# A change to a kernel

A Trainium2 kernel in raw Bass. Each change is traced through the code before it is run; then its result is given, and at the end why.

## The inputs

From the reference program:

~~~python
kernel_name = 'mk_seq_preln_d1_jaxref_r8_5d7cf7'
~~~

The reference program's inputs, by name, type and shape:

~~~text
L0_attn_hidden_states: float32 [32, 256, 128]
L0_attn_Wq: float32 [128, 128]
L0_attn_Wk: float32 [128, 128]
L0_attn_Wv: float32 [128, 128]
L0_attn_Wg: float32 [128, 128]
L0_attn_Wo: float32 [128, 128]
L0_attn_lepe_w: float32 [128, 1, 5]
L0_attn_lepe_b: float32 [128]
L0_ffn_kernel: bfloat16 [128, 128]
L0_ffn_input_scale: float32 [1]
L0_ffn_kernel_scale: float32 [1]
L0_ffn_bias: bfloat16 [128]
~~~

## The kernel

This version passes the check below. Parts that the changes do not touch are left out, as marked.

~~~python
from collections import namedtuple
from contextlib import ExitStack
import concourse.bass as bass
from concourse import mybir
P = 128
D = 128
B, S = 32, 256
H, DK = 8, 16
HALF = DK // 2
TAPS = 5
EPS = 1e-5
ROPE_BASE = 10000.0
TPB = S // P
BPU = 2
TPU = TPB * BPU
U = B // BPU
W = TPU * P
DEN = H
NW = D + DEN
LAG = 4
UNROLL = 4
F32 = mybir.dt.float32
# ... lines 23 to 25 left out
ALU = mybir.AluOpType
ACT = mybir.ActivationFunctionType
Unit = namedtuple("Unit", "n r")
def unit(step, back):
    return Unit(step.n - back, (step.r - back) % UNROLL)
def live(u):
    return not isinstance(u.n, int) or 0 <= u.n < U
def begun(u, back):
    return not isinstance(u.n, int) or u.n >= back
def count(u, back=0):
    n = u.n - back
    return min(n, U - 1) + 1 if isinstance(n, int) else n + 1
def run_steps(eng, step):
    for t in range(UNROLL):
        step(Unit(t, t % UNROLL))
    with eng.Fori(UNROLL, U, UNROLL) as i:
        for k in range(UNROLL):
            step(Unit(i + k, k))
    for t in range(U, U + LAG):
        step(Unit(t, t % UNROLL))
def build(nc, x, wq, wk, wv, wg, wo, lepe_w, lepe_b, ffn_w, s_in, s_k, ffn_b,
          cos_c, sin_c, ident_c, mask_c, hmask_c, sel_c, vrow_c, out):
    ctx = ExitStack()
    with ctx:
        def sb(name, shape, dt=F32):
            return ctx.enter_context(nc.sbuf_tensor(name, shape, dt))
        def ps(name, shape):
            return ctx.enter_context(nc.psum_tensor(name, shape, F32))
        def sem(name):
            return ctx.enter_context(nc.semaphore(name))
# ... lines 56 to 68 left out
        conv_w = sb("conv_w", [P, TAPS])
# ... lines 70 to 79 left out
        qr = sb("qr", [P, W])
        qn = sb("qn", [P, W])
        minus_half = sb("minus_half", [P, TPU])
        minus_one = sb("minus_one", [P, TPU])
        eps = sb("eps", [P, TPU])
        xs = sb("xs", [P, UNROLL, TPU, D])
        st1 = sb("st1", [P, 2, TPU, 6])
        mv1 = sb("mv1", [P, 2, TPU, 2])
        nm1 = sb("nm1", [P, 2, TPU])
        ve1 = sb("ve1", [P, 2, TPU])
        rs1 = sb("rs1", [P, 2, TPU])
        nmr1 = sb("nmr1", [P, 2, TPU])
        h = sb("h", [P, 2, TPU, D])
        hT = sb("hT", [P, 2, W])
        rc = sb("rc", [P, BPU, TPB, 2, D])
        rs = sb("rs", [P, BPU, TPB, 2, D])
        qk = sb("qk", [P, 2, BPU, 2, TPB * 2, D // 2])
        gv = sb("gv", [P, UNROLL, TPU, 2 * D + 1])
        qT = sb("qT", [P, 2, W])
        vT = sb("vT", [P, 2, BPU, S])
# ... lines 100 to 102 left out
        vrow = sb("vrow", [3 * BPU, 2, NW], BF16)
        kvs = sb("kvs", [P, 2, BPU, NW])
        acc = sb("acc", [P, 2, BPU, S])
        rden = sb("rden", [P, TPU, H])
        t1 = sb("t1", [P, TPU, D])
        t2 = sb("t2", [P, 2, TPU, D])
        o = sb("o", [P, 2, TPU, D])
        oT = sb("oT", [P, 2, W])
        x2 = sb("x2", [P, 2, TPU, D])
        st2 = sb("st2", [P, 2, TPU, 6])
        mv2 = sb("mv2", [P, 2, TPU, 2])
        nm2 = sb("nm2", [P, 2, TPU])
        ve2 = sb("ve2", [P, 2, TPU])
        rs2 = sb("rs2", [P, 2, TPU])
        nmr2 = sb("nmr2", [P, 2, TPU])
# ... lines 118 to 136 left out
        x_in = [sem(f"x_in{r}") for r in range(UNROLL)]
# ... lines 138 to 144 left out
        const_set = sem("const_set")
        stats1_done = sem("stats1_done")
        aggr1_done = sem("aggr1_done")
        nm1_done = sem("nm1_done")
        pow1_done = sem("pow1_done")
        rstd1_done = sem("rstd1_done")
        h_done = sem("h_done")
        hT_filled = sem("hT_filled")
        hT_done = sem("hT_done")
# ... lines 154 to 156 left out
        rope_done = [sem(f"rope_done{j}") for j in range(BPU)]
        qk_done = [sem(f"qk_done{j}") for j in range(BPU)]
        vT_filled = sem("vT_filled")
        vT_done = sem("vT_done")
        tap0_done = sem("tap0_done")
        conv_done = [sem(f"conv_done{j}") for j in range(TAPS - 1)]
        vsp1 = sem("vsp1")
        vsp2 = sem("vsp2")
        vsp_done = sem("vsp_done")
        vrow_filled = sem("vrow_filled")
        vrow_done = sem("vrow_done")
        qT_filled = sem("qT_filled")
        qT_done = sem("qT_done")
        kv_filled = sem("kv_filled")
        kvs_done = sem("kvs_done")
        num_filled = sem("num_filled")
# ... lines 173 to 177 left out
        oT_filled = sem("oT_filled")
        oT_done = sem("oT_done")
        proj_filled = sem("proj_filled")
        x2_done = sem("x2_done")
        stats2_done = sem("stats2_done")
        aggr2_done = sem("aggr2_done")
        nm2_done = sem("nm2_done")
        pow2_done = sem("pow2_done")
        rstd2_done = sem("rstd2_done")
        h2_done = sem("h2_done")
        h2T_filled = sem("h2T_filled")
        q8_done = sem("q8_done")
        y_filled = sem("y_filled")
        yb_done = sem("yb_done")
        yc_done = sem("yc_done")
        ob_done = sem("ob_done")
# ... lines 194 to 197 left out
        def _(sp):
            def load_x(u):
                if begun(u, UNROLL):
                    sp.wait_ge(x2_done, count(u, UNROLL))
                sp.dma_start(xs[:, u.r], x_v[u.n]).then_inc(x_in[u.r], 16)
            def store(u):
                if not live(u):
                    return
                sp.wait_ge(ob_done, count(u))
                sp.dma_start(out_v[u.n], ob[:, u.r % 2]).then_inc(ob_free[u.r % 2], 16)
            load_x(Unit(0, 0))
            def step(t):
                if live(unit(t, 4)):
                    store(unit(t, 4))
                if live(unit(t, -1)):
                    load_x(unit(t, -1))
            for t in range(UNROLL):
                step(Unit(t, t))
            with sp.Fori(UNROLL, U - UNROLL, UNROLL) as i:
                for k in range(UNROLL):
                    step(Unit(i + k, k))
            for t in range(U - UNROLL, U + LAG):
                step(Unit(t, t % UNROLL))
            for r in range(2):
                sp.wait_ge(ob_free[r], 16 + 16 * (U // 2))
        @block.scalar
        def _(act):
# ... lines 225 to 232 left out
            for dst, src in loads:
                act.dma_start(dst, src).then_inc(c_in, 16)
            assert len(loads) == N_LOADS
            act.wait_ge(c_in, 16 * N_LOADS)
            def quantise(u):
                act.wait_ge(h2T_filled, count(u))
                if begun(u, 1):
                    act.wait_ge(y_filled, count(u, 1))
                act.nop(nofuse=True)
                nc.scalar.activation(q8[:, u.r % 2], p_h2T, ACT.Copy, scale=rsc[:, 0:1],
                                     saturate=False).then_inc(q8_done, 1)
            def norm1(u):
                if not live(u):
                    return
                s = u.r % 2
                act.wait_ge(rstd1_done, count(u))
                if begun(u, 2):
                    act.wait_ge(hT_filled, count(u, 2))
                for t in range(TPU):
                    last = nc.scalar.activation(h[:, s, t], xs[:, u.r, t], ACT.Identity, scale=rs1[:, s, t:t + 1],
                                                bias=nmr1[:, s, t:t + 1])
                last.then_inc(h_done, 1)
            def norm2(u):
                if not live(u):
                    return
                s = u.r % 2
                act.wait_ge(rstd2_done, count(u))
                if begun(u, 1):
                    act.wait_ge(h2T_filled, count(u, 1))
                for t in range(TPU):
                    last = nc.scalar.activation(h2[:, s, t], x2[:, s, t], ACT.Identity, scale=rs2[:, s, t:t + 1],
                                                bias=nmr2[:, s, t:t + 1])
                last.then_inc(h2_done, 1)
            def quantise_if_small(u):
                if not live(u):
                    return
                with act.If(is_small == 1):
                    quantise(u)
            def move_vT(u):
                if not live(u):
                    return
                act.wait_ge(vT_filled, count(u))
                if begun(u, 2):
                    act.wait_ge(vsp_done, count(u, 2))
                if begun(u, 2):
                    act.wait_ge(conv_done[-1], count(u, 2))
                for j in range(BPU):
                    last = nc.scalar.activation(vT[:, u.r % 2, j], p_vT[:, j], ACT.Copy,
                                                accum_out=vsum[:, u.r % 2, j:j + 1])
                last.then_inc(vT_done, 1)
                if begun(u, 2):
                    act.wait_ge(lepe_filled, count(u, 2))
                nc.scalar.activation(acc[:, u.r % 2], p_vT, ACT.Identity, scale=conv_w[:, TAPS // 2:TAPS // 2 + 1],
                                     bias=conv_b[:, 0:1]).then_inc(tap0_done, 1)
            def move_y(u):
                if not live(u):
                    return
                act.wait_ge(y_filled, count(u))
                if begun(u, 1):
                    act.wait_ge(yc_done, count(u, 1))
                nc.scalar.activation(yb[:, u.r % 2], p_y[:].rearrange("p (t d) -> p t d", t=TPU), ACT.Copy,
                                     scale=ysc[:, 0:1]).then_inc(yb_done, 1)
            def move_qT(u):
                if not live(u):
                    return
                act.wait_ge(qT_filled, count(u))
                if begun(u, 2):
                    act.wait_ge(num_filled, count(u, 2))
                nc.scalar.activation(qT[:, u.r % 2], p_qT[:], ACT.Copy).then_inc(qT_done, 1)
            def move_vrow(u):
                if not live(u):
                    return
                act.wait_ge(vrow_filled, count(u))
                nc.scalar.activation(vrow[:, u.r % 2, 0:D], p_vrow, ACT.Copy).then_inc(vrow_done, 1)
            def move_oT(u):
                if not live(u):
                    return
                act.wait_ge(oT_filled, count(u))
                if begun(u, 1):
                    act.wait_ge(proj_filled, count(u, 1))
                nc.scalar.activation(oT[:, u.r % 2], p_oT, ACT.Copy).then_inc(oT_done, 1)
            def move_hT(u):
                if not live(u):
                    return
                act.wait_ge(hT_filled, count(u))
                if begun(u, 2):
                    act.wait_ge(gv_filled[-1], count(u, 2))
                nc.scalar.activation(hT[:, u.r % 2], p_hT, ACT.Copy).then_inc(hT_done, 1)
            def move_gv(u, j):
                if not live(u):
                    return
                act.wait_ge(gv_filled[j], count(u))
                if begun(u, 3):
                    act.wait_ge(o_done, count(u, 3))
                nc.scalar.activation(gv[:, u.r, TPB * j:TPB * (j + 1), 0:2 * D], p_gv[j][:],
                                     ACT.Copy).then_inc(gv_done[j], 1)
            def step(t):
                move_hT(unit(t, 1))
                move_oT(unit(t, 3))
                move_vT(unit(t, 2))
                move_qT(unit(t, 2))
                move_vrow(unit(t, 2))
                norm2(unit(t, 3))
                move_gv(unit(t, 1), 0)
                quantise_if_small(unit(t, 3))
                move_gv(unit(t, 1), 1)
                move_y(unit(t, 3))
                norm1(unit(t, 0))
            act.wait_ge(w_ready, 1)
            is_small = act.value_load(small[0:1, 0:1], min_val=0, max_val=1)
            run_steps(act, step)
        @block.gpsimd
        def _(pool):
            nc.gpsimd.memset(minus_half[:], -0.5)
            nc.gpsimd.memset(minus_one[:], -1.0)
            nc.gpsimd.memset(eps[:], EPS)
            for r in range(2):
                nc.gpsimd.memset(ob[:, r, 0, 0:1], 0.0).then_inc(ob_free[r], 16)
            nc.gpsimd.memset(gv[:, :, :, 2 * D:2 * D + 1], 1.0).then_inc(const_set, 1)
            pool.wait_ge(const_set, 1)
            def add_rope(u):
                if not live(u):
                    return
                for j in range(BPU):
                    pool.wait_ge(rope_done[j], count(u))
                    if begun(u, 2):
                        pool.wait_ge(kv_filled, count(u, 2))
                    nc.gpsimd.tensor_tensor(
                        qk[:, u.r % 2, j].rearrange("p q t d -> p t q d"),
                        rc[:, j].rearrange("p a h (q d) -> p (a h) q d", q=2),
                        rs[:, j].rearrange("p a h (q d) -> p (a h) q d", q=2), ALU.add).then_inc(qk_done[j], 1)
            def gate(u):
                if not live(u):
                    return
                pool.wait_ge(t2_done, count(u))
                if begun(u, 1):
                    pool.wait_ge(oT_filled, count(u, 1))
                nc.gpsimd.tensor_tensor(o[:, u.r % 2], t2[:, u.r % 2], gv[:, u.r, :, 0:D],
                                        ALU.mult).then_inc(o_done, 1)
            def split_vsum(u):
                if not live(u):
                    return
                s = u.r % 2
                pool.wait_ge(vT_done, count(u))
                if begun(u, 2):
                    pool.wait_ge(vrow_filled, count(u, 2))
                pool.nop(nofuse=True)
                nc.gpsimd.tensor_scalar(vsp[:, s, :, 0], vsum[:, s], 1.0, 0.0, ALU.mult,
                                        ALU.add).then_inc(vsp1, 1)
                pool.wait_ge(vsp1, count(u))
                nc.gpsimd.tensor_tensor(vres[:, s], vsum[:, s], vsp[:, s, :, 0], ALU.subtract)
                nc.gpsimd.tensor_tensor(vsp[:, s, :, 1], vsum[:, s], vsp[:, s, :, 0],
                                        ALU.subtract).then_inc(vsp2, 1)
                pool.wait_ge(vsp2, count(u))
                nc.gpsimd.tensor_tensor(vsp[:, s, :, 2], vres[:, s], vsp[:, s, :, 1],
                                        ALU.subtract).then_inc(vsp_done, 1)
            def rstd(u, mv, nm, ve, rst, nmr, aggr_done, nm_done, pow_done, rstd_done):
                s = u.r % 2
                pool.wait_ge(aggr_done, count(u))
                nc.gpsimd.tensor_tensor(nm[:, s], mv[:, s, :, 0], minus_one[:], ALU.mult)
                nc.gpsimd.tensor_tensor(ve[:, s], mv[:, s, :, 1], eps[:], ALU.add).then_inc(nm_done, 1)
                pool.wait_ge(nm_done, count(u))
                nc.gpsimd.tensor_tensor(rst[:, s], ve[:, s], minus_half[:], ALU.pow).then_inc(pow_done, 1)
                pool.wait_ge(pow_done, count(u))
                nc.gpsimd.tensor_tensor(nmr[:, s], nm[:, s], rst[:, s], ALU.mult).then_inc(rstd_done, 1)
            def rstd1(u):
                if not live(u):
                    return
                if begun(u, 2):
                    pool.wait_ge(h_done, count(u, 2))
                rstd(u, mv1, nm1, ve1, rs1, nmr1, aggr1_done, nm1_done, pow1_done, rstd1_done)
            def rstd2(u):
                if not live(u):
                    return
                if begun(u, 1):
                    pool.wait_ge(h2_done, count(u, 1))
                rstd(u, mv2, nm2, ve2, rs2, nmr2, aggr2_done, nm2_done, pow2_done, rstd2_done)
            def final_sum(u):
                if not live(u):
                    return
                s = u.r % 2
                pool.wait_ge(yc_done, count(u))
                pool.wait_ge(ob_free[s], (u.n - s) * 8 + 16)
                nc.gpsimd.tensor_tensor(ob[:, s], x2[:, s], yc[:, s], ALU.add).then_inc(ob_done, 1)
            def step(t):
                gate(unit(t, 3))
                add_rope(unit(t, 2))
                split_vsum(unit(t, 2))
                rstd2(unit(t, 3))
                final_sum(unit(t, 4))
                rstd1(unit(t, 0))
            run_steps(pool, step)
        @block.vector
        def _(dve):
# ... lines 427 to 462 left out
            def quantise_if_wide(u):
                if not live(u):
                    return
                def link_nth(n, ins):
                    ins.then_inc(rounding[n], 1)
                    dve.wait_ge(rounding[n], count(u))
                    dve.nop(nofuse=True)
                with dve.If(is_small == 0):
                    dve.wait_ge(h2T_filled, count(u))
                    if begun(u, 1):
                        dve.wait_ge(y_filled, count(u, 1))
                    dve.nop(nofuse=True)
                    link_nth(8, nc.vector.tensor_scalar(qv[:], p_h2T, rsc[:, 0:1], None, ALU.mult))
                    round_e4m3fn(q16[:], W, link_nth)
                    nc.vector.tensor_copy(qe[:, 0:1], rsc[:, 0:1]).then_inc(q8_done, 1)
            def rope(u, j):
                if not live(u):
                    return
                dve.wait_ge(qk_filled[j], count(u))
                if begun(u, 1):
                    dve.wait_ge(qk_done[j], count(u, 1))
                nc.vector.tensor_tensor(rc[:, j], p_qk[j][:], cos_t[:].rearrange("p a (h d) -> p a h d", h=2),
                                        ALU.mult)
                nc.vector.tensor_tensor(rs[:, j], p_qk[j][:, :, ::-1, :],
                                        sin_t[:].rearrange("p a (h d) -> p a h d", h=2),
                                        ALU.mult).then_inc(rope_done[j], 1)
# ... lines 489 to 498 left out
            def add_lepe(u):
                if not live(u):
                    return
                dve.wait_ge(lepe_filled, count(u))
                dve.wait_ge(t1_done, count(u))
                if begun(u, 2):
                    dve.wait_ge(o_done, count(u, 2))
                nc.vector.tensor_tensor(t2[:, u.r % 2], t1[:], p_lepe[:], ALU.add).then_inc(t2_done, 1)
            def stats(u, src, st, mv, stats_done, aggr_done):
                for t in range(TPU):
                    last = nc.vector.bn_stats(st[:, u.r % 2, t], src[:, t])
                last.then_inc(stats_done, 1)
                dve.wait_ge(stats_done, count(u))
                dve.nop(nofuse=True)
                for t in range(TPU):
                    last = nc.vector.bn_aggr(mv[:, u.r % 2, t], st[:, u.r % 2, t])
                last.then_inc(aggr_done, 1)
            def stats1(u):
                if not live(u):
                    return
                dve.wait_ge(x_in[u.r], (u.n - u.r) * (16 // UNROLL) + 16)
                if begun(u, 2):
                    dve.wait_ge(h_done, count(u, 2))
                stats(u, xs[:, u.r], st1, mv1, stats1_done, aggr1_done)
            def conv(u, first, end):
                if not live(u):
                    return
                s = u.r % 2
                if first == 0:
                    dve.wait_ge(vT_done, count(u))
                    dve.wait_ge(tap0_done, count(u))
                for n in range(first, end):
                    k = (0, 1, 3, 4)[n]
                    off = k - TAPS // 2
                    lo, hi = max(0, -off), min(S, S - off)
                    if n:
                        dve.wait_ge(conv_done[n - 1], count(u))
                    part = acc[:, s, :, lo:hi]
                    nc.vector.scalar_tensor_tensor(out=part, in0=vT[:, s, :, lo + off:hi + off],
                                                   scalar=conv_w[:, k:k + 1], in1=part, op0=ALU.mult,
                                                   op1=ALU.add).then_inc(conv_done[n], 1)
            def mask_kv(u):
                if not live(u):
                    return
                s = u.r % 2
                dve.wait_ge(kv_filled, count(u))
                if begun(u, 2):
                    dve.wait_ge(num_filled, count(u, 2))
                nc.vector.tensor_tensor(kvs[:, s, :, 0:D], p_kv[:, :, 0:D],
                                        mask[:].unsqueeze(1).to_broadcast([P, BPU, D]), ALU.mult)
                nc.vector.tensor_tensor(kvs[:, s, :, D:NW], p_kv[:, :, D:D + 1].to_broadcast([P, BPU, H]),
                                        hmask[:].unsqueeze(1).to_broadcast([P, BPU, H]),
                                        ALU.mult).then_inc(kvs_done, 1)
            def residual(u):
                if not live(u):
                    return
                s = u.r % 2
                dve.wait_ge(proj_filled, count(u))
                if begun(u, 2):
                    dve.wait_ge(ob_done, count(u, 2))
                nc.vector.tensor_tensor(x2[:, s], xs[:, u.r], p_proj, ALU.add).then_inc(x2_done, 1)
                dve.wait_ge(x2_done, count(u))
                stats(u, x2[:, s], st2, mv2, stats2_done, aggr2_done)
            def add_bias(u):
                if not live(u):
                    return
                s = u.r % 2
                dve.wait_ge(yb_done, count(u))
                nc.vector.tensor_tensor(yc[:, s], yb[:, s], fb[:].unsqueeze(1).to_broadcast([P, TPU, D]),
                                        ALU.add).then_inc(yc_done, 1)
            def step(t):
                rope(unit(t, 2), 0)
                add_bias(unit(t, 4))
                rope(unit(t, 2), 1)
                residual(unit(t, 3))
                conv(unit(t, 2), 0, 2)
                mask_kv(unit(t, 2))
                conv(unit(t, 2), 2, 4)
                divide(unit(t, 2))
                stats1(unit(t, 0))
                quantise_if_wide(unit(t, 3))
                add_lepe(unit(t, 2))
            setup()
            nc.vector.tensor_copy(qe[:, 0:1], ysc[:]).then_inc(w_ready, 1)
# ... lines 583 to 586 left out
        def _(pe):
# ... lines 588 to 597 left out
            def attend(u):
                if not live(u):
                    return
                s = u.r % 2
                pe.wait_ge(qT_done, count(u))
                pe.wait_ge(kvs_done, count(u))
                pe.wait_ge(vrow_done, count(u))
                if begun(u, 1):
                    pe.wait_ge(x2_done, count(u, 1))
                for t in range(TPU):
                    j = t // TPB
                    nc.tensor.matmul(p_num[:, t, 0:NW], qT[:, s, t * P:(t + 1) * P], kvs[:, s, j],
                                     start=True, stop=False)
                    last = nc.tensor.matmul(p_num[:, t, 0:NW], sel[:, j], vrow[:, s], start=False, stop=True)
                last.then_inc(num_filled, 1)
            def transpose_lepe(u):
                if not live(u):
                    return
                s = u.r % 2
                pe.wait_ge(conv_done[-1], count(u))
                if begun(u, 1):
                    pe.wait_ge(oT_done, count(u, 1))
                for t in range(TPU):
                    a = t % TPB
                    last = nc.tensor.transpose(p_lepe[:, t], acc[:, s, t // TPB, a * P:(a + 1) * P], ident[:])
                last.then_inc(lepe_filled, 1)
            def transpose_v(u):
                if not live(u):
                    return
                pe.wait_ge(gv_done[0], count(u))
                pe.wait_ge(gv_done[1], count(u))
                for t in range(TPU):
                    a = t % TPB
                    last = nc.tensor.transpose(p_vT[:, t // TPB, a * P:(a + 1) * P], gv[:, u.r, t, D:2 * D], ident[:])
                last.then_inc(vT_filled, 1)
            def transpose_h(u):
                if not live(u):
                    return
                s = u.r % 2
                pe.wait_ge(h_done, count(u))
                if begun(u, 1):
                    pe.wait_ge(gv_done[1], count(u, 1))
                for t in range(TPU):
                    last = nc.tensor.transpose(p_hT[:, t * P:(t + 1) * P], h[:, s, t], ident[:])
                last.then_inc(hT_filled, 1)
            def transpose_q(u):
# ... lines 644 to 649 left out
                for t in range(TPU):
                    last = nc.tensor.transpose(p_qT[:, t * P:(t + 1) * P], qk_tile(u, 0, t), ident[:])
                last.then_inc(qT_filled, 1)
            def key_value(u):
                if not live(u):
                    return
                if begun(u, 1):
                    pe.wait_ge(t1_done, count(u, 1))
                for t in range(TPU):
                    last = nc.tensor.matmul(p_kv[:, t // TPB, 0:D + 1], qk_tile(u, 1, t), gv[:, u.r, t, D:2 * D + 1],
                                            start=(t % TPB == 0), stop=(t % TPB == TPB - 1))
                last.then_inc(kv_filled, 1)
            def transpose_h2(u):
                if not live(u):
                    return
                s = u.r % 2
                pe.wait_ge(h2_done, count(u))
                pe.wait_ge(qT_done, count(u, -1))
                for t in range(TPU):
                    last = nc.tensor.transpose(p_h2T[:, t * P:(t + 1) * P], h2[:, s, t], identb[:])
                last.then_inc(h2T_filled, 1)
            def vsum_rows(u):
                if not live(u):
                    return
                s = u.r % 2
                pe.wait_ge(vsp_done, count(u))
                pe.wait_ge(rope_done[0], count(u))
                nc.tensor.matmul(p_vrow, vsp[:, s].rearrange("p j c -> p (j c)"), identb[:], start=True,
                                 stop=True).then_inc(vrow_filled, 1)
            def project_h(u, j):
                if not live(u):
                    return
                s = u.r % 2
                pe.wait_ge(hT_done, count(u))
                if begun(u, 1):
                    pe.wait_ge(rope_done[j], count(u, 1))
                if j == 0 and begun(u, 1):
                    pe.wait_ge(tap0_done, count(u, 1))
                    pe.wait_ge(vrow_done, count(u, 1))
                for a in range(TPB):
                    t = TPB * j + a
                    last_qk = nc.tensor.matmul(p_qk[j][:, a].rearrange("p h d -> p (h d)"),
                                               hT[:, s, t * P:(t + 1) * P],
                                               w_qk[:].rearrange("p a q d -> p (a q d)"), start=True, stop=True)
                    last_gv = nc.tensor.matmul(p_gv[j][:, a], hT[:, s, t * P:(t + 1) * P],
                                               w_gv[:].rearrange("p g d -> p (g d)"), start=True, stop=True)
                last_qk.then_inc(qk_filled[j], 1)
                last_gv.then_inc(gv_filled[j], 1)
# ... lines 698 to 705 left out
            def ffn(u):
                if not live(u):
                    return
                s = u.r % 2
                pe.wait_ge(q8_done, count(u))
                pe.nop(nofuse=True)
                def products(q):
                    for t in range(TPU):
                        last = nc.tensor.matmul(p_y[:, t * P:(t + 1) * P], q[:, t * P:(t + 1) * P], fwq[:],
                                                start=True, stop=True)
                    last.then_inc(y_filled, 1)
                with pe.If(is_small == 1):
                    products(q8[:, s])
                with pe.If(is_small == 0):
                    products(q16)
            def project_o(u):
                if not live(u):
                    return
                s = u.r % 2
                pe.wait_ge(oT_done, count(u))
                pe.wait_ge(t1_done, count(u))
                for t in range(TPU):
                    last = nc.tensor.matmul(p_proj[:, t], oT[:, s, t * P:(t + 1) * P], w_o[:], start=True, stop=True)
                last.then_inc(proj_filled, 1)
            def step(t):
                transpose_h(unit(t, 1))
                transpose_o(unit(t, 3))
                project_o(unit(t, 3))
                transpose_v(unit(t, 2))
                transpose_q(unit(t, 2))
                key_value(unit(t, 2))
                vsum_rows(unit(t, 2))
                project_h(unit(t, 1), 0)
                attend(unit(t, 2))
                transpose_h2(unit(t, 3))
                transpose_lepe(unit(t, 2))
                project_h(unit(t, 1), 1)
                ffn(unit(t, 3))
            run_steps(pe, step)
N_LOADS = 18
N_ROUNDING = 9
SMALL = 21.0
_INS = ["L0_attn_hidden_states", "L0_attn_Wq", "L0_attn_Wk", "L0_attn_Wv", "L0_attn_Wg", "L0_attn_Wo",
        "L0_attn_lepe_w", "L0_attn_lepe_b", "L0_ffn_kernel", "L0_ffn_input_scale", "L0_ffn_kernel_scale",
# ... lines 750 to 762 left out
    scale = f32(DK) ** f32(-0.5)
# ... lines 764 to 770 left out
def kernel(**inputs):
# ... lines 772 to 778 left out
    for name, a in named:
        arrays[f"in_{name}_dram"] = a
        args.append(nc.dram_tensor(f"in_{name}_dram", a.shape, _mybir.dt.from_np(a.dtype), kind="ExternalInput").ap())
    args.append(nc.dram_tensor("out_dram", (B, S, D), F32, kind="ExternalOutput").ap())
# ... lines 783 to 786 left out
~~~

## The check

Each version is built for the chip and then run in the instruction-level simulator with its race detector on. The run must end, and the outputs must be finite and agree with the reference within bounds. A version can fail by a data race, a semaphore race, a deadlock, NaN or inf, wrong values, a read of memory that it has not written, or a refusal by the build. The simulator fills memory that was never written with NaN and refuses most reads of bytes that still belong to an earlier tile.

## Change 1, to the kernel above

~~~diff
--- before.py
+++ after.py
@@ -30,6 +30,9 @@
     return Unit(step.n - back, (step.r - back) % UNROLL)
 def live(u):
     return not isinstance(u.n, int) or 0 <= u.n < U
+def reach(k):
+    off = k - TAPS // 2
+    return max(0, -off), min(S, S - off)
 def begun(u, back):
     return not isinstance(u.n, int) or u.n >= back
 def count(u, back=0):
@@ -80,12 +83,9 @@
         qr = sb("qr", [P, W])
         qn = sb("qn", [P, W])
         minus_half = sb("minus_half", [P, TPU])
-        minus_one = sb("minus_one", [P, TPU])
-        eps = sb("eps", [P, TPU])
         xs = sb("xs", [P, UNROLL, TPU, D])
         st1 = sb("st1", [P, 2, TPU, 6])
         mv1 = sb("mv1", [P, 2, TPU, 2])
-        nm1 = sb("nm1", [P, 2, TPU])
         ve1 = sb("ve1", [P, 2, TPU])
         rs1 = sb("rs1", [P, 2, TPU])
         nmr1 = sb("nmr1", [P, 2, TPU])
@@ -103,6 +103,7 @@
         vrow = sb("vrow", [3 * BPU, 2, NW], BF16)
         kvs = sb("kvs", [P, 2, BPU, NW])
         acc = sb("acc", [P, 2, BPU, S])
+        outer = sb("outer", [P, 2, len(OUTER), BPU, S])
         rden = sb("rden", [P, TPU, H])
         t1 = sb("t1", [P, TPU, D])
         t2 = sb("t2", [P, 2, TPU, D])
@@ -111,7 +112,6 @@
         x2 = sb("x2", [P, 2, TPU, D])
         st2 = sb("st2", [P, 2, TPU, 6])
         mv2 = sb("mv2", [P, 2, TPU, 2])
-        nm2 = sb("nm2", [P, 2, TPU])
         ve2 = sb("ve2", [P, 2, TPU])
         rs2 = sb("rs2", [P, 2, TPU])
         nmr2 = sb("nmr2", [P, 2, TPU])
@@ -145,9 +145,9 @@
         const_set = sem("const_set")
         stats1_done = sem("stats1_done")
         aggr1_done = sem("aggr1_done")
-        nm1_done = sem("nm1_done")
+        ve1_done = sem("ve1_done")
         pow1_done = sem("pow1_done")
-        rstd1_done = sem("rstd1_done")
+        nmr1_done = sem("nmr1_done")
         h_done = sem("h_done")
         hT_filled = sem("hT_filled")
         hT_done = sem("hT_done")
@@ -159,7 +159,9 @@
         vT_filled = sem("vT_filled")
         vT_done = sem("vT_done")
         tap0_done = sem("tap0_done")
-        conv_done = [sem(f"conv_done{j}") for j in range(TAPS - 1)]
+        conv_done = [sem(f"conv_done{n}") for n in range(len(INNER))]
+        outer_done = [sem(f"outer_done{n}") for n in range(len(OUTER))]
+        outer_added = [sem(f"outer_added{n}") for n in range(len(OUTER))]
         vsp1 = sem("vsp1")
         vsp2 = sem("vsp2")
         vsp_done = sem("vsp_done")
@@ -181,9 +183,9 @@
         x2_done = sem("x2_done")
         stats2_done = sem("stats2_done")
         aggr2_done = sem("aggr2_done")
-        nm2_done = sem("nm2_done")
+        ve2_done = sem("ve2_done")
         pow2_done = sem("pow2_done")
-        rstd2_done = sem("rstd2_done")
+        nmr2_done = sem("nmr2_done")
         h2_done = sem("h2_done")
         h2T_filled = sem("h2T_filled")
         q8_done = sem("q8_done")
@@ -236,8 +238,6 @@
             act.wait_ge(c_in, 16 * N_LOADS)
             def quantise(u):
                 act.wait_ge(h2T_filled, count(u))
-                if begun(u, 1):
-                    act.wait_ge(y_filled, count(u, 1))
                 act.nop(nofuse=True)
                 nc.scalar.activation(q8[:, u.r % 2], p_h2T, ACT.Copy, scale=rsc[:, 0:1],
                                      saturate=False).then_inc(q8_done, 1)
@@ -245,7 +245,7 @@
                 if not live(u):
                     return
                 s = u.r % 2
-                act.wait_ge(rstd1_done, count(u))
+                act.wait_ge(nmr1_done, count(u))
                 if begun(u, 2):
                     act.wait_ge(hT_filled, count(u, 2))
                 for t in range(TPU):
@@ -256,9 +256,7 @@
                 if not live(u):
                     return
                 s = u.r % 2
-                act.wait_ge(rstd2_done, count(u))
-                if begun(u, 1):
-                    act.wait_ge(h2T_filled, count(u, 1))
+                act.wait_ge(nmr2_done, count(u))
                 for t in range(TPU):
                     last = nc.scalar.activation(h2[:, s, t], x2[:, s, t], ACT.Identity, scale=rs2[:, s, t:t + 1],
                                                 bias=nmr2[:, s, t:t + 1])
@@ -274,22 +272,34 @@
                 act.wait_ge(vT_filled, count(u))
                 if begun(u, 2):
                     act.wait_ge(vsp_done, count(u, 2))
-                if begun(u, 2):
                     act.wait_ge(conv_done[-1], count(u, 2))
                 for j in range(BPU):
                     last = nc.scalar.activation(vT[:, u.r % 2, j], p_vT[:, j], ACT.Copy,
                                                 accum_out=vsum[:, u.r % 2, j:j + 1])
                 last.then_inc(vT_done, 1)
+            def conv_middle(u):
+                if not live(u):
+                    return
+                act.wait_ge(vT_filled, count(u))
                 if begun(u, 2):
                     act.wait_ge(lepe_filled, count(u, 2))
                 nc.scalar.activation(acc[:, u.r % 2], p_vT, ACT.Identity, scale=conv_w[:, TAPS // 2:TAPS // 2 + 1],
                                      bias=conv_b[:, 0:1]).then_inc(tap0_done, 1)
+            def conv_outer(u, n):
+                if not live(u):
+                    return
+                k = OUTER[n]
+                lo, hi = reach(k)
+                off = k - TAPS // 2
+                act.wait_ge(vT_done, count(u))
+                if begun(u, 2):
+                    act.wait_ge(outer_added[n], count(u, 2))
+                nc.scalar.activation(outer[:, u.r % 2, n, :, lo:hi], vT[:, u.r % 2, :, lo + off:hi + off], ACT.Copy,
+                                     scale=conv_w[:, k:k + 1]).then_inc(outer_done[n], 1)
             def move_y(u):
                 if not live(u):
                     return
                 act.wait_ge(y_filled, count(u))
-                if begun(u, 1):
-                    act.wait_ge(yc_done, count(u, 1))
                 nc.scalar.activation(yb[:, u.r % 2], p_y[:].rearrange("p (t d) -> p t d", t=TPU), ACT.Copy,
                                      scale=ysc[:, 0:1]).then_inc(yb_done, 1)
             def move_qT(u):
@@ -303,6 +313,8 @@
                 if not live(u):
                     return
                 act.wait_ge(vrow_filled, count(u))
+                if begun(u, 2):
+                    act.wait_ge(num_filled, count(u, 2))
                 nc.scalar.activation(vrow[:, u.r % 2, 0:D], p_vrow, ACT.Copy).then_inc(vrow_done, 1)
             def move_oT(u):
                 if not live(u):
@@ -327,46 +339,46 @@
                 nc.scalar.activation(gv[:, u.r, TPB * j:TPB * (j + 1), 0:2 * D], p_gv[j][:],
                                      ACT.Copy).then_inc(gv_done[j], 1)
             def step(t):
-                move_hT(unit(t, 1))
+                conv_middle(unit(t, 2))
+                conv_outer(unit(t, 2), 0)
+                conv_outer(unit(t, 2), 1)
+                norm2(unit(t, 4))
+                quantise_if_small(unit(t, 4))
                 move_oT(unit(t, 3))
-                move_vT(unit(t, 2))
+                move_gv(unit(t, 1), 1)
+                move_y(unit(t, 4))
+                norm1(unit(t, 0))
+                move_gv(unit(t, 1), 0)
+                move_vrow(unit(t, 2))
                 move_qT(unit(t, 2))
-                move_vrow(unit(t, 2))
-                norm2(unit(t, 3))
-                move_gv(unit(t, 1), 0)
-                quantise_if_small(unit(t, 3))
-                move_gv(unit(t, 1), 1)
-                move_y(unit(t, 3))
-                norm1(unit(t, 0))
+                move_hT(unit(t, 0))
+                move_vT(unit(t, 1))
             act.wait_ge(w_ready, 1)
             is_small = act.value_load(small[0:1, 0:1], min_val=0, max_val=1)
             run_steps(act, step)
         @block.gpsimd
         def _(pool):
             nc.gpsimd.memset(minus_half[:], -0.5)
-            nc.gpsimd.memset(minus_one[:], -1.0)
-            nc.gpsimd.memset(eps[:], EPS)
             for r in range(2):
                 nc.gpsimd.memset(ob[:, r, 0, 0:1], 0.0).then_inc(ob_free[r], 16)
             nc.gpsimd.memset(gv[:, :, :, 2 * D:2 * D + 1], 1.0).then_inc(const_set, 1)
             pool.wait_ge(const_set, 1)
-            def add_rope(u):
-                if not live(u):
-                    return
-                for j in range(BPU):
-                    pool.wait_ge(rope_done[j], count(u))
-                    if begun(u, 2):
-                        pool.wait_ge(kv_filled, count(u, 2))
-                    nc.gpsimd.tensor_tensor(
-                        qk[:, u.r % 2, j].rearrange("p q t d -> p t q d"),
-                        rc[:, j].rearrange("p a h (q d) -> p (a h) q d", q=2),
-                        rs[:, j].rearrange("p a h (q d) -> p (a h) q d", q=2), ALU.add).then_inc(qk_done[j], 1)
+            def add_rope(u, j):
+                if not live(u):
+                    return
+                pool.wait_ge(rope_done[j], count(u))
+                if begun(u, 2):
+                    pool.wait_ge(kv_filled, count(u, 2))
+                nc.gpsimd.tensor_tensor(
+                    qk[:, u.r % 2, j].rearrange("p q t d -> p t q d"),
+                    rc[:, j].rearrange("p a h (q d) -> p (a h) q d", q=2),
+                    rs[:, j].rearrange("p a h (q d) -> p (a h) q d", q=2), ALU.add).then_inc(qk_done[j], 1)
             def gate(u):
                 if not live(u):
                     return
                 pool.wait_ge(t2_done, count(u))
-                if begun(u, 1):
-                    pool.wait_ge(oT_filled, count(u, 1))
+                if begun(u, 2):
+                    pool.wait_ge(oT_filled, count(u, 2))
                 nc.gpsimd.tensor_tensor(o[:, u.r % 2], t2[:, u.r % 2], gv[:, u.r, :, 0:D],
                                         ALU.mult).then_inc(o_done, 1)
             def split_vsum(u):
@@ -386,27 +398,34 @@
                 pool.wait_ge(vsp2, count(u))
                 nc.gpsimd.tensor_tensor(vsp[:, s, :, 2], vres[:, s], vsp[:, s, :, 1],
                                         ALU.subtract).then_inc(vsp_done, 1)
-            def rstd(u, mv, nm, ve, rst, nmr, aggr_done, nm_done, pow_done, rstd_done):
-                s = u.r % 2
-                pool.wait_ge(aggr_done, count(u))
-                nc.gpsimd.tensor_tensor(nm[:, s], mv[:, s, :, 0], minus_one[:], ALU.mult)
-                nc.gpsimd.tensor_tensor(ve[:, s], mv[:, s, :, 1], eps[:], ALU.add).then_inc(nm_done, 1)
-                pool.wait_ge(nm_done, count(u))
-                nc.gpsimd.tensor_tensor(rst[:, s], ve[:, s], minus_half[:], ALU.pow).then_inc(pow_done, 1)
-                pool.wait_ge(pow_done, count(u))
-                nc.gpsimd.tensor_tensor(nmr[:, s], nm[:, s], rst[:, s], ALU.mult).then_inc(rstd_done, 1)
-            def rstd1(u):
-                if not live(u):
-                    return
+            def pow1(u):
+                if not live(u):
+                    return
+                s = u.r % 2
+                pool.wait_ge(ve1_done, count(u))
                 if begun(u, 2):
                     pool.wait_ge(h_done, count(u, 2))
-                rstd(u, mv1, nm1, ve1, rs1, nmr1, aggr1_done, nm1_done, pow1_done, rstd1_done)
-            def rstd2(u):
-                if not live(u):
-                    return
+                nc.gpsimd.tensor_tensor(rs1[:, s], ve1[:, s], minus_half[:], ALU.pow).then_inc(pow1_done, 1)
+            def pow2(u):
+                if not live(u):
+                    return
+                s = u.r % 2
+                pool.wait_ge(ve2_done, count(u))
                 if begun(u, 1):
                     pool.wait_ge(h2_done, count(u, 1))
-                rstd(u, mv2, nm2, ve2, rs2, nmr2, aggr2_done, nm2_done, pow2_done, rstd2_done)
+                nc.gpsimd.tensor_tensor(rs2[:, s], ve2[:, s], minus_half[:], ALU.pow).then_inc(pow2_done, 1)
+            def sum_outer(u):
+                if not live(u):
+                    return
+                s = u.r % 2
+                pool.wait_ge(conv_done[-1], count(u))
+                for n in range(2):
+                    pool.wait_ge(outer_done[n], count(u))
+                    if n:
+                        pool.wait_ge(outer_added[0], count(u))
+                    lo, hi = reach(OUTER[n])
+                    part = acc[:, s, :, lo:hi]
+                    nc.gpsimd.tensor_tensor(part, part, outer[:, s, n, :, lo:hi], ALU.add).then_inc(outer_added[n], 1)
             def final_sum(u):
                 if not live(u):
                     return
@@ -415,12 +434,14 @@
                 pool.wait_ge(ob_free[s], (u.n - s) * 8 + 16)
                 nc.gpsimd.tensor_tensor(ob[:, s], x2[:, s], yc[:, s], ALU.add).then_inc(ob_done, 1)
             def step(t):
-                gate(unit(t, 3))
-                add_rope(unit(t, 2))
+                pow1(unit(t, 0))
                 split_vsum(unit(t, 2))
-                rstd2(unit(t, 3))
+                sum_outer(unit(t, 2))
                 final_sum(unit(t, 4))
-                rstd1(unit(t, 0))
+                add_rope(unit(t, 1), 0)
+                pow2(unit(t, 3))
+                add_rope(unit(t, 1), 1)
+                gate(unit(t, 2))
             run_steps(pool, step)
         @block.vector
         def _(dve):
@@ -469,8 +490,6 @@
                     dve.nop(nofuse=True)
                 with dve.If(is_small == 0):
                     dve.wait_ge(h2T_filled, count(u))
-                    if begun(u, 1):
-                        dve.wait_ge(y_filled, count(u, 1))
                     dve.nop(nofuse=True)
                     link_nth(8, nc.vector.tensor_scalar(qv[:], p_h2T, rsc[:, 0:1], None, ALU.mult))
                     round_e4m3fn(q16[:], W, link_nth)
@@ -504,39 +523,72 @@
                 if begun(u, 2):
                     dve.wait_ge(o_done, count(u, 2))
                 nc.vector.tensor_tensor(t2[:, u.r % 2], t1[:], p_lepe[:], ALU.add).then_inc(t2_done, 1)
-            def stats(u, src, st, mv, stats_done, aggr_done):
-                for t in range(TPU):
-                    last = nc.vector.bn_stats(st[:, u.r % 2, t], src[:, t])
-                last.then_inc(stats_done, 1)
-                dve.wait_ge(stats_done, count(u))
+            def stats1(u):
+                if not live(u):
+                    return
+                s = u.r % 2
+                dve.wait_ge(x_in[u.r], (u.n - u.r) * (16 // UNROLL) + 16)
+                for t in range(TPU):
+                    last = nc.vector.bn_stats(st1[:, s, t], xs[:, u.r, t])
+                last.then_inc(stats1_done, 1)
+                dve.wait_ge(stats1_done, count(u))
                 dve.nop(nofuse=True)
                 for t in range(TPU):
-                    last = nc.vector.bn_aggr(mv[:, u.r % 2, t], st[:, u.r % 2, t])
-                last.then_inc(aggr_done, 1)
-            def stats1(u):
-                if not live(u):
-                    return
-                dve.wait_ge(x_in[u.r], (u.n - u.r) * (16 // UNROLL) + 16)
+                    last = nc.vector.bn_aggr(mv1[:, s, t], st1[:, s, t])
+                last.then_inc(aggr1_done, 1)
+                dve.wait_ge(aggr1_done, count(u))
+                dve.nop(nofuse=True)
+                nc.vector.tensor_scalar(ve1[:, s], mv1[:, s, :, 1], 1.0, EPS, ALU.mult,
+                                        ALU.add).then_inc(ve1_done, 1)
+            def negate_mean1(u):
+                if not live(u):
+                    return
+                s = u.r % 2
+                dve.wait_ge(pow1_done, count(u))
                 if begun(u, 2):
                     dve.wait_ge(h_done, count(u, 2))
-                stats(u, xs[:, u.r], st1, mv1, stats1_done, aggr1_done)
-            def conv(u, first, end):
-                if not live(u):
-                    return
-                s = u.r % 2
-                if first == 0:
-                    dve.wait_ge(vT_done, count(u))
+                nc.vector.scalar_tensor_tensor(out=nmr1[:, s], in0=mv1[:, s, :, 0], scalar=-1.0, in1=rs1[:, s],
+                                               op0=ALU.mult, op1=ALU.mult).then_inc(nmr1_done, 1)
+            def stats2(u):
+                if not live(u):
+                    return
+                s = u.r % 2
+                dve.wait_ge(x2_done, count(u))
+                for t in range(TPU):
+                    last = nc.vector.bn_stats(st2[:, s, t], x2[:, s, t])
+                last.then_inc(stats2_done, 1)
+                dve.wait_ge(stats2_done, count(u))
+                dve.nop(nofuse=True)
+                for t in range(TPU):
+                    last = nc.vector.bn_aggr(mv2[:, s, t], st2[:, s, t])
+                last.then_inc(aggr2_done, 1)
+                dve.wait_ge(aggr2_done, count(u))
+                dve.nop(nofuse=True)
+                nc.vector.tensor_scalar(ve2[:, s], mv2[:, s, :, 1], 1.0, EPS, ALU.mult,
+                                        ALU.add).then_inc(ve2_done, 1)
+            def negate_mean2(u):
+                if not live(u):
+                    return
+                s = u.r % 2
+                dve.wait_ge(pow2_done, count(u))
+                nc.vector.scalar_tensor_tensor(out=nmr2[:, s], in0=mv2[:, s, :, 0], scalar=-1.0, in1=rs2[:, s],
+                                               op0=ALU.mult, op1=ALU.mult).then_inc(nmr2_done, 1)
+            def conv_inner(u, n):
+                if not live(u):
+                    return
+                s = u.r % 2
+                k = INNER[n]
+                lo, hi = reach(k)
+                off = k - TAPS // 2
+                dve.wait_ge(vT_done, count(u))
+                if n == 0:
                     dve.wait_ge(tap0_done, count(u))
-                for n in range(first, end):
-                    k = (0, 1, 3, 4)[n]
-                    off = k - TAPS // 2
-                    lo, hi = max(0, -off), min(S, S - off)
-                    if n:
-                        dve.wait_ge(conv_done[n - 1], count(u))
-                    part = acc[:, s, :, lo:hi]
-                    nc.vector.scalar_tensor_tensor(out=part, in0=vT[:, s, :, lo + off:hi + off],
-                                                   scalar=conv_w[:, k:k + 1], in1=part, op0=ALU.mult,
-                                                   op1=ALU.add).then_inc(conv_done[n], 1)
+                else:
+                    dve.wait_ge(conv_done[0], count(u))
+                part = acc[:, s, :, lo:hi]
+                nc.vector.scalar_tensor_tensor(out=part, in0=vT[:, s, :, lo + off:hi + off],
+                                               scalar=conv_w[:, k:k + 1], in1=part, op0=ALU.mult,
+                                               op1=ALU.add).then_inc(conv_done[n], 1)
             def mask_kv(u):
                 if not live(u):
                     return
@@ -554,11 +606,7 @@
                     return
                 s = u.r % 2
                 dve.wait_ge(proj_filled, count(u))
-                if begun(u, 2):
-                    dve.wait_ge(ob_done, count(u, 2))
                 nc.vector.tensor_tensor(x2[:, s], xs[:, u.r], p_proj, ALU.add).then_inc(x2_done, 1)
-                dve.wait_ge(x2_done, count(u))
-                stats(u, x2[:, s], st2, mv2, stats2_done, aggr2_done)
             def add_bias(u):
                 if not live(u):
                     return
@@ -567,16 +615,19 @@
                 nc.vector.tensor_tensor(yc[:, s], yb[:, s], fb[:].unsqueeze(1).to_broadcast([P, TPU, D]),
                                         ALU.add).then_inc(yc_done, 1)
             def step(t):
-                rope(unit(t, 2), 0)
+                stats1(unit(t, 0))
+                conv_inner(unit(t, 2), 0)
+                conv_inner(unit(t, 2), 1)
+                negate_mean1(unit(t, 0))
+                rope(unit(t, 1), 1)
+                rope(unit(t, 1), 0)
+                quantise_if_wide(unit(t, 4))
                 add_bias(unit(t, 4))
-                rope(unit(t, 2), 1)
                 residual(unit(t, 3))
-                conv(unit(t, 2), 0, 2)
                 mask_kv(unit(t, 2))
-                conv(unit(t, 2), 2, 4)
+                stats2(unit(t, 3))
                 divide(unit(t, 2))
-                stats1(unit(t, 0))
-                quantise_if_wide(unit(t, 3))
+                negate_mean2(unit(t, 3))
                 add_lepe(unit(t, 2))
             setup()
             nc.vector.tensor_copy(qe[:, 0:1], ysc[:]).then_inc(w_ready, 1)
@@ -614,7 +665,7 @@
                 if not live(u):
                     return
                 s = u.r % 2
-                pe.wait_ge(conv_done[-1], count(u))
+                pe.wait_ge(outer_added[-1], count(u))
                 if begun(u, 1):
                     pe.wait_ge(oT_done, count(u, 1))
                 for t in range(TPU):
@@ -673,7 +724,7 @@
                     return
                 s = u.r % 2
                 pe.wait_ge(vsp_done, count(u))
-                pe.wait_ge(rope_done[0], count(u))
+                pe.wait_ge(rope_done[0], count(u, -1))
                 nc.tensor.matmul(p_vrow, vsp[:, s].rearrange("p j c -> p (j c)"), identb[:], start=True,
                                  stop=True).then_inc(vrow_filled, 1)
             def project_h(u, j):
@@ -685,7 +736,8 @@
                     pe.wait_ge(rope_done[j], count(u, 1))
                 if j == 0 and begun(u, 1):
                     pe.wait_ge(tap0_done, count(u, 1))
-                    pe.wait_ge(vrow_done, count(u, 1))
+                if j == 0 and begun(u, 2):
+                    pe.wait_ge(vrow_done, count(u, 2))
                 for a in range(TPB):
                     t = TPB * j + a
                     last_qk = nc.tensor.matmul(p_qk[j][:, a].rearrange("p h d -> p (h d)"),
@@ -728,21 +780,23 @@
                     last = nc.tensor.matmul(p_proj[:, t], oT[:, s, t * P:(t + 1) * P], w_o[:], start=True, stop=True)
                 last.then_inc(proj_filled, 1)
             def step(t):
-                transpose_h(unit(t, 1))
+                attend(unit(t, 3))
+                project_h(unit(t, 1), 1)
+                project_h(unit(t, 1), 0)
+                transpose_h2(unit(t, 4))
                 transpose_o(unit(t, 3))
+                key_value(unit(t, 2))
+                ffn(unit(t, 4))
                 project_o(unit(t, 3))
-                transpose_v(unit(t, 2))
                 transpose_q(unit(t, 2))
-                key_value(unit(t, 2))
                 vsum_rows(unit(t, 2))
-                project_h(unit(t, 1), 0)
-                attend(unit(t, 2))
-                transpose_h2(unit(t, 3))
+                transpose_h(unit(t, 0))
                 transpose_lepe(unit(t, 2))
-                project_h(unit(t, 1), 1)
-                ffn(unit(t, 3))
+                transpose_v(unit(t, 1))
             run_steps(pe, step)
 N_LOADS = 18
+INNER = (1, 3)
+OUTER = (0, 4)
 N_ROUNDING = 9
 SMALL = 21.0
 _INS = ["L0_attn_hidden_states", "L0_attn_Wq", "L0_attn_Wk", "L0_attn_Wv", "L0_attn_Wg", "L0_attn_Wo",
~~~

### Trace

**Step 1. The diff, in its order.**
- `reach(k)`: helper for the tap window; `INNER = (1, 3)` and `OUTER = (0, 4)` are module names.
- `minus_one`, `eps`, `nm1`, `nm2` go; `outer` `[P, 2, 2, BPU, S]` comes.
- Semaphores: `nm*`/`rstd*` become `ve*`/`nmr*`; `conv_done` shrinks to two; `outer_done` and `outer_added` are new.
- ACT: `quantise` and `move_y` lose a wait each; `norm2` loses `h2T_filled`; `move_vT` is split into `move_vT` and `conv_middle`; `conv_outer` is new; `move_vrow` gains `num_filled`; `step` is reordered with new lags.
- Pool: `add_rope` takes `j`; `gate` uses back 2; `rstd` shrinks to `pow1`/`pow2`; `sum_outer` is new; `step` is reordered.
- DVE: statistics are split into `stats1/2` and `negate_mean1/2`; `conv_inner` is new; `residual` loses `ob_done`; `step` is reordered.
- PE: `transpose_lepe` waits `outer_added`; `vsum_rows` and `project_h` change offsets; `step` is reordered, with `key_value` now ahead of `transpose_q`.

**Step 2. Statistics chain.** Are the new operands written before use? `mv1` comes from `bn_aggr`, then `aggr1_done`, then `ve1` by `tensor_scalar` with immediates 1.0 and EPS, then `ve1_done`. Pool's `pow1` writes `rs1`, and `negate_mean1` waits `pow1_done` and forms `-mean * rs1`. All are SBUF operands, legal for both engines. `minus_half` is set on Pool behind `const_set`. Slot reuse of `rs1`: `h_done` back 2. Closed. For `ve2`, `stats2(u)` follows `negate_mean2(u-1)` on DVE, which waited `pow2_done(u-1)`; the second slot is safe.

**Step 3. Convolution.** Taps 1, 2 and 3 land in `acc`, then `sum_outer` waits `conv_done[-1]` and `outer_done[n]`, adds taps 0 and 4, and serialises the second add on `outer_added[0]`. For k=0, `reach` gives lo 2, hi 256, with source 0:254. For k=4 it gives lo 0, hi 254, with source 2:256. The written part of `outer` equals the read part, so no unwritten bytes are read. Reuse waits `outer_added[n]` back 2. Could `move_vT(u)` overwrite `vT` under `conv_outer(u-2)`? `move_vT(u)` waits `vT_filled(u)`, which `transpose_v(u)` raises behind `transpose_lepe(u-1)` and its wait on `outer_added[-1]`; `sum_outer` had waited `outer_done[n]` before that, and `conv_done[-1]` back 2 covers DVE. Closed.

**Step 4. PSUM around `p_vT` and `p_vrow`.** `transpose_v(t-1)` ends PE step t. The earlier `p_vT` was read by `conv_middle(t-2)`, and `project_h(t-1, 0)` waits `tap0_done` back 1 in the same step. `vsum_rows(t-2)` waits `rope_done[0]` for unit t-1; the next `project_h(t, 0)` waits `vrow_done` back 2, which is t-2. At u=31, `count(u, -1)` is min(32, 31)+1 = 32, reachable. The bank declarations are left out.

**Step 5. Deadlock.** DVE step t holds `divide(t-2)`, whose unit is attended at the head of PE step t+1. Does PE need anything behind that divide to finish step t? `attend(t-2)` needs `kvs_done(t-2)` and `x2_done(t-3)`, both earlier in DVE step t, and `qT_done` and `vrow_done` from ACT step t. `transpose_lepe(t-2)` needs `conv_inner`, at the head of DVE step t. `norm2(t-4)` in ACT step t needs `negate_mean2(t-4)` in DVE step t-1, behind `divide(t-3)`, which the first PE instruction group of step t releases. No cycle appears in the printed lines.

**Step 6. Removed waits.** `y_filled` back 1 before `q8`: `move_y(u-1)` precedes `quantise(u)` on ACT and itself waited `y_filled`. In the wide branch `add_bias(u-1)` waited `yb_done`, which followed `y_filled`. `residual` without `ob_done` back 2: `x2(u)` overwrites what `final_sum(u-2)` read. On PE, `project_o(u)` follows `transpose_o(u)`, which reads `o(u)`; `gate(u)` is on Pool step u+2, and `final_sum(u-2)` is earlier in that step. Pool order carries it, given the unprinted `transpose_o` wait on `o_done`.

**Step 7. `key_value` moved ahead of `transpose_q`.** It reads `qk_tile(u, 1, t)`, the `qk` buffer, whose writer is Pool's `add_rope`, with `.then_inc(qk_done[j], 1)`. Which wait orders that read? Its only printed wait is `if begun(u, 1): pe.wait_ge(t1_done, count(u, 1))`. No printed PE line waits on `qk_done`; formerly `transpose_q(u)` stood before it on PE and reads the same buffer (its own waits are left out), so its waits protected both. They now come later.

A steady trip, t=10: `key_value(8)` follows `transpose_o(7)`. That reads `o(7)`, produced by `gate(7)` at the end of Pool step 9, behind `add_rope(8, 0)` and `add_rope(8, 1)`. Each Q7 core works in order, and completion needs all eight cores, so that `o_done` would carry the order.

First trip, t=2: `key_value(0)`. `attend(-1)`, `transpose_h2(-2)` and `transpose_o(-1)` return at `live`. `begun(0, 1)` is false, so `key_value(0)` has no printed wait at all.

**Step 8. Can another PE wait before that point stand in?** At t=2 PE has passed `project_h(1, 1)` and `project_h(1, 0)`: `hT_done` 2, `rope_done[j]` 1, `tap0_done` 1.
- `rope_done[j]` comes from DVE before `add_rope(0, j)` even starts.
- `hT_done(1)` rests on `norm1(1)`, `negate_mean1(1)` and `pow1(1)`; `pow1(1)` is first in Pool step 1, ahead of `add_rope(0, ·)`.
- `tap0_done(0)` rests on `vT_filled(0)`, thus `gv_done(0)`; Pool is absent.
- `qk_done(0)` is awaited by DVE `rope(1, j)`, but PE has only waited for `rope_done` 1, not 2.

At the end of step 1, `transpose_h(1)` and `transpose_v(0)` add only `h_done` and `gv_done`. So the Pool write of `qk[:, 0]` and the PE read of it are unordered. `qk_tile` is left out, but its call yields an operand and shows no wait.

**Step 9. Remaining places.** `gate` back 2 matches the two slots of `o`. `move_vrow` now waits `num_filled` back 2, as `attend` lags further. `transpose_h2` at lag 4 waits `qT_done` of u+1, moved in ACT step t-1. These hold.

**Step 10. Weighing.** The unordered access is in the prologue, for unit 0, on every run: PE reading `qk` against `add_rope(0, ·)`. If PE gets there early, the bytes are unwritten, which could show as NaN or an uninitialised read; yet the missing order exists whatever the timing. The forecast is a data race on `qk`; the reservation is an unseen wait in `qk_tile`.

Verdict before the run: it fails with a data race (chance of passing: 10 in 100).

### Result

The version failed with a data race.

~~~text
RaceCondition: Single-core race (core 0)
READ(qk) without proper synchronization with prior op WRITE(qk) which is Pool instruction #12, but this READ is only synchronized with Pool instructions through #11.
Prior Instruction I-608 :  PL TensorTensor wait:S[rope_done0]>=1 out=[dt.float32@qk_set:[[2048, 128], [64, 4], [256, 2], [1, 64]]] in=[dt.float32@rc_set:[[1024, 128], [1, 512]], dt.float32@rs_set:[[1024, 128], [1, 512]]] op=AluOpType.add  update:S[qk_done0]++1
Current Instruction I-1791 :  PE Matmult out=[dt.float32@p_num_set:[[1024, 128], [1, 129]]] in=[dt.float32@gv_set+128:[[4112, 128], [1, 129]], dt.float32@qk_set+256:[[2048, 128], [1, 128]]] start_tensor_calc=True stop_tensor_calc=False tile_size=(128, 128) tile_position=(0, 0) 
~~~

## Trying a fix

Steps 7 and 8 found this fault. The READ(qk) by I-1791 is the first `key_value(0)` matmul, on `qk_set+256`; I-608, Pool instruction #12, is `add_rope(0, 0)`, incrementing `qk_done0`. PE is ordered only through Pool #11. `key_value` must wait for both `qk_done[j]` itself.

~~~diff
--- before.py
+++ after.py
@@ -707,4 +707,6 @@
                 if begun(u, 1):
                     pe.wait_ge(t1_done, count(u, 1))
+                for j in range(BPU):
+                    pe.wait_ge(qk_done[j], count(u))
                 for t in range(TPU):
                     last = nc.tensor.matmul(p_kv[:, t // TPB, 0:D + 1], qk_tile(u, 1, t), gv[:, u.r, t, D:2 * D + 1],
~~~

Both halves of `qk` are then written before any matmul of `key_value`, and the Pool memset of the ones column in `gv` is ordered too. PE step t waits for `add_rope(t-2, j)` of Pool step t-1, which needs nothing from PE at or after this point, so no cycle appears. Reuse of `qk` stays covered, since `rope_done[j]` rests on a `project_h` issued after `transpose_q(u-2)`. The left-out PSUM aliases and the waits in `transpose_q` remain the main risk. Chance of passing: 87 in 100.

The patched version passed the check.

The pass confirms that two waits before the product close the reported race, and that no second fault hides behind it in this check; the patched version was not run on a chip. The patch cures the fault and keeps the change's new order of `key_value` and `transpose_q`. It gives up only freedom to start the product before both adds finish. The waits for `j` 0 and 1 were not tested apart. The try's "must wait for both `qk_done[j]` itself" is too strict: any wait on PE ahead of the product that covers both adds would order the read.

## Why change 1 failed

The Trainium skill's page "Trainium Architecture — The Big Picture" says that engines run in parallel and synchronize only through semaphores. A PE read therefore has to follow a wait that covers the Pool write.

In the passing kernel `transpose_q(u)` stood before `key_value(u)` on PE. Its waits are left out, so that they protected both reads is likely, not printed.

On a chip, Pool and PE are independent, so PE could multiply unfinished `qk`; not run.

The trace in hindsight. Step 8 decided it, with step 7 finding the moved read. Recounted: `hT_done` 2, `rope_done[j]` 1, the `pow1(1)` order, and `gate(7)` behind `add_rope(8, ·)` in Pool step 9 all hold.

Step 4 has a false count: `U = B // BPU` is 16, so there is no unit 31. The last unit is 15, where `count(u, -1)` is min(16, 15) + 1 = 16; that value is reachable, so the step's conclusion stands.

Step 8's "Pool is absent" for `tap0_done(0)` is false. `conv_middle(0)` in ACT step 2 follows `norm1(1)` of ACT step 1, which waited for `nmr1_done` 2 and so rests on `pow1(1)`. That still lies ahead of `add_rope(0, 0)` on Pool, so the finding stands.

Step 7 rested on the left-out waits of `transpose_q`, and its steady trip on the left-out wait of `transpose_o`; step 6 used the latter too. Step 8's doubt about an unseen wait in `qk_tile` is settled by the race. Step 4 left the bank declarations open; the patched version reports no fault there.

To carry over. When a change moves one reader of a buffer ahead of another on the same engine, list the waits the first reader carried for both, and test the first trip, where `begun` guards drop the remaining waits.
